# A change to a kernel

A Trainium2 kernel in raw Bass. Each change is traced through the code before it is run; then its result is given, and at the end why.

## The inputs

From the reference program:

~~~python
kernel_name = 'mk_vit_tower_cls_d1_tok_img1024_r4_1972a4'
~~~

The reference program's inputs, by name, type and shape:

~~~text
x: float32 [32, 64, 256, 4]
cls_tok: float32 [1, 1, 256]
L0_tok_Wq_w: float32 [64, 64]
L0_tok_Wq_b: float32 [64]
L0_tok_Wk_w: float32 [64, 64]
L0_tok_Wk_b: float32 [64]
L0_tok_Wv_w: float32 [64, 64]
L0_tok_Wv_b: float32 [64]
L0_tok_w_bias: float32 [256, 256]
L0_tok_out_w: float32 [256, 256]
L0_tok_out_b: float32 [256]
L0_tok_ln_g: float32 [256]
L0_tok_ln_b: float32 [256]
L0_tok_local_mask: bool [256, 256]
L0_attn_Wq: float32 [256, 256]
L0_attn_Wkv: float32 [256, 1280]
L0_attn_Wout: float32 [1024, 256]
L0_ffn_g1: float32 [256]
L0_ffn_Wq: float32 [256, 256]
L0_ffn_Wdkv: float32 [256, 128]
L0_ffn_Wuk: float32 [128, 256]
L0_ffn_Wuv: float32 [128, 256]
L0_ffn_Wo: float32 [256, 256]
L0_ffn_g2: float32 [256]
L0_ffn_gate_w: float32 [256, 8]
L0_ffn_w1: float32 [8, 256, 512]
L0_ffn_w2: float32 [8, 512, 256]
~~~

## The kernel

This version passes the check below. Parts that the changes do not touch are left out, as marked.

~~~python
from contextlib import ExitStack
import numpy as np
import concourse.bass as bass
from concourse import mybir
class Names:
    pass
F32 = mybir.dt.float32
F32R = mybir.dt.float32r
BF16 = mybir.dt.bfloat16
U8 = mybir.dt.uint8
I32 = mybir.dt.int32
U32 = mybir.dt.uint32
# ... lines 13 to 15 left out
P = 128
F, L, H = 64, 256, 4
MODEL = F * H
KT = MODEL // P
LT = L // P
SEQ = L + 1
HEADS, DK, DV = 16, 16, 64
PAIRS = HEADS // 2
GROUPS = HEADS // 4
QCOLS = L + 2
KCOLS = L + 4
NEXP, HID = 8, 512
# ... lines 28 to 37 left out
def sbuf(nc, ctx, name, shape, dt=F32):
    return ctx.enter_context(nc.sbuf_tensor(name, shape, dt))
# ... lines 40 to 42 left out
def sems(nc, ctx, *names):
    held = [nc.alloc_semaphore(n) for n in names]
    ctx.callback(release, nc, held)
    return held
# ... lines 47 to 51 left out
def load_constants(nc, v, a):
    with ExitStack() as ctx:
# ... lines 54 to 81 left out
        ps = ctx.enter_context(nc.psum_tensor("ps0", [P, 8, 512], F32))
        (zeroed, tables, ld_bd, ld_w, ld_mask, ld_bias, ld_cls, all_rows, mask_f, wb_ready, wbT, bias_split,
         cls_stats, cls_norm, cls_T, cls_Tc, cls_proj, cls_sq, cls_ss, cls_rn, cls_unit, cls_vb, cls_mul, cls_sum,
         cls_pair, cls_step, cls_v, identr, cls_lift, cls_rstd, powers, wv_high, ew_done) = sems(
# ... lines 86 to 91 left out
        def _(sp):
# ... lines 93 to 127 left out
            sp.dma_start(v.wukv[:], a.wukv).then_inc(ld_w, 16)
# ... lines 129 to 131 left out
        def _(pool):
# ... lines 133 to 139 left out
            pool.memset(v.blk4[:], 1.0).then_inc(zeroed, 1)
# ... lines 141 to 152 left out
            pool.affine_select(out=v.ident[:], in_=v.ident[:], compare_op=ALU.not_equal, fill=1.0, base=0,
                               pattern=[[-1, P]], channel_multiplier=1).then_inc(tables, 1)
# ... lines 155 to 157 left out
            pool.affine_select(out=v.causal_q[:], in_=v.causal_q[:], compare_op=ALU.is_ge, fill=MASKED, base=0,
                               pattern=[[0, 2], [-1, P]], channel_multiplier=1).then_inc(tables, 1)
            pool.affine_select(out=v.causal_k[:], in_=v.causal_k[:], compare_op=ALU.is_ge, fill=MASKED, base=1,
                               pattern=[[-1, 2], [1, P + 1]], channel_multiplier=-1).then_inc(tables, 1)
            pool.affine_select(out=onesel[:], in_=onesel[:], compare_op=ALU.not_equal, fill=1.0, base=-DK,
                               pattern=[[-32, 4]], channel_multiplier=1).then_inc(tables, 1)
            pool.affine_select(out=v.blk4[:], in_=v.blk4[:], compare_op=ALU.is_ge, fill=0.0, base=0,
                               pattern=[[-32, 4]], channel_multiplier=1).then_inc(tables, 1)
            pool.wait_ge(tables, 7)
            pool.affine_select(out=v.blk4[:], in_=v.blk4[:], compare_op=ALU.is_ge, fill=0.0, base=31,
                               pattern=[[32, 4]], channel_multiplier=-1).then_inc(tables, 1)
            pool.wait_ge(tables, 8)
            for r in range(3):
                pool.affine_select(out=mask80[:], in_=mask80[:], compare_op=ALU.not_equal, fill=1.0, base=-32 * r,
                                   pattern=[[-1, HEADS], [0, DV]], channel_multiplier=1).then_inc(tables, 1)
# ... lines 173 to 195 left out
        def _(act):
# ... lines 197 to 208 left out
            for s in range(LT):
                act.activation(v.ewT[:, s, :], ps[:, s, 0:L], ACT.Exp).then_inc(ew_done, 1)
        @block.vector
        def _(dve):
# ... lines 213 to 259 left out
            dve.tensor_tensor(qkn[:].rearrange("p (g d) -> p g d", d=DK),
                              ps[0:1, 3, :].rearrange("p (g d) -> p g d", d=DK),
                              rn[:, 0:32].unsqueeze(2).to_broadcast([1, 32, DK]), ALU.mult).then_inc(cls_unit, 1)
            dve.tensor_tensor(vn[:].rearrange("p (g d) -> p g d", d=DV),
                              ps[0:1, 4:6, :].rearrange("p a (g d) -> p (a g) d", d=DV),
                              rn[:, 32:48].unsqueeze(2).to_broadcast([1, 16, DV]), ALU.mult).then_inc(cls_unit, 1)
# ... lines 266 to 278 left out
            dve.tensor_reduce(sums[:], qkw[:].rearrange("p w (h d) -> p w h d", d=DK), AX.X, ALU.add).then_inc(cls_sum, 1)
# ... lines 280 to 332 left out
def mixer_and_attention(nc, v, a, nb):
    with ExitStack() as ctx:
# ... lines 335 to 372 left out
        vc = sbuf(nc, ctx, "vc", [P, LT, HEADS])
        V = sbuf(nc, ctx, "V", [P, 2, LT, HEADS * DV])
# ... lines 375 to 391 left out
        ps = ctx.enter_context(nc.psum_tensor("psA", [P, 8, 512], F32))
        (x_loaded, x2_ready, q_done, kv_done, eq_done, ek_done, ev_done, den_done, den_t, den_r, num_done, y_done,
         hpre_done, ln_stats, ln_rooted, ln_done, h1_done, ln2_stats, ln2_rooted, xn_done, xn_T, xT_done, xh_done,
         xl_done) = sems(
# ... lines 396 to 398 left out
        (kT_done, k_sq, cls_done, prl_done, racl_done, k_lift, k_inv, v_done, v_sq, v_ss, v_lift, v_rn, v_c,
         v_ready, p_sq, p_hi, p_ready, acl_done, qT_done, q_sq, qn_done, q_lift, q_inv) = sems(
# ... lines 401 to 403 left out
        (sim_done, relu_done, prob_done, av_done, o_copied, o_sq, o_ss, ss_done, cleared) = sems(
            nc, ctx, "sim_done", "relu_done", "prob_done", "av_done", "o_copied", "o_sq", "o_ss", "ss_done", "cleared")
        kl_done, ql_done, k_out, q_out, moved0, moved1, o_sums, sums_copied, kn_done = sems(
            nc, ctx, "kl_done", "ql_done", "k_out", "q_out", "moved0", "moved1", "o_sums", "sums_copied", "kn_done")
        (o_low, o_lift, o_rooted, o_norms, o_tanh, o_scale, sc_turned, sc_hi, sc_split, sc_spread, oT_done, out_done,
         h2_done, h2_stored, h1_kept, pool_step) = sems(
# ... lines 410 to 415 left out
        VPIECES = ((0, 0, 4), (0, 1, 5), (1, 0, 7), (1, 1, 4))
        CLS, KN, QN, SUMS = 256, 320, 352, 256
        SBANK = (7, 4)
        def need(eng, sem, n):
            if not isinstance(n, int) or n > 0:
                eng.wait_ge(sem, n)
# ... lines 422 to 492 left out
        def _(pool):
# ... lines 494 to 520 left out
            def value_scale(j, t):
                pool.wait_ge(v_rn, 2 * j + t + 1)
                pool.wait_ge(k_inv, j + 1)
                pool.tensor_tensor(vc[:, t], vrn[:, t], rk[:, t], ALU.mult).then_inc(v_c, 1)
# ... lines 525 to 549 left out
        def _(act):
            def mixer(j):
# ... lines 552 to 554 left out
                for t in range(LT):
                    act.wait_ge(kv_done, LT * j + t + 1)
                    act.activation(ekv[:, t, 0], ps[:, BK0 + t, :].rearrange("p (a n) -> p a n", a=2)[:, :, 0:P],
                                   ACT.Exp).then_inc(ek_done, 1)
# ... lines 559 to 572 left out
            def values(j, n):
                t, half, bank = VPIECES[n]
# ... lines 575 to 578 left out
                act.activation(vsq[:, n % 2], ps[:, bank, :], ACT.Square).then_inc(v_sq, 1)
# ... lines 580 to 588 left out
            def take_outputs(i, d, p):
                act.wait_ge(av_done, PAIRS * i + p + 1)
                act.activation(oTs[:, d, p], ps[:, 2 + p % 2, 0:QCOLS], ACT.Copy).then_inc(o_copied, 1)
# ... lines 592 to 652 left out
        def _(dve):
# ... lines 654 to 677 left out
            def inverses(j, hp):
                dve.wait_ge(den_t, j + 1)
                dve.reciprocal(den[:, hp], den[:, hp]).then_inc(den_r, 1)
# ... lines 681 to 707 left out
            def key_norms(j):
# ... lines 709 to 713 left out
                dve.reciprocal(rk[:], km[:]).then_inc(k_inv, 1)
# ... lines 715 to 733 left out
            def value_rows(j, e, t):
                dve.wait_ge(v_c, 2 * j + t + 1)
                dve.tensor_tensor(V[:, e, t].rearrange("p (g d) -> p g d", d=DV),
                                  Vr[:, t].rearrange("p (g d) -> p g d", d=DV),
                                  vc[:, t].unsqueeze(2).to_broadcast([P, HEADS, DV]), ALU.mult).then_inc(v_ready, 1)
            def query_norms(j, e):
# ... lines 740 to 743 left out
                dve.reciprocal(rq[:, e], qm[:]).then_inc(q_inv, 1)
# ... lines 745 to 755 left out
            def output_norms(i, d):
# ... lines 757 to 763 left out
                dve.wait_ge(o_copied, PAIRS * i + PAIRS)
# ... lines 765 to 771 left out
            def output_scale_turned(i):
                dve.wait_ge(o_scale, 3 * i + 1)
                dve.wait_ge(o_tanh, i + 1)
                for r in range(2):
                    dve.tensor_tensor(osc[:, :, 32 * r:32 * r + HEADS], oth[:], ors[:], ALU.mult).then_inc(o_scale, 1)
# ... lines 777 to 782 left out
            def scale_outputs(i, d, m):
# ... lines 784 to 786 left out
                dve.tensor_tensor(OT[:, m % 2], ps[:, 5 + 2 * (m % 2), :].rearrange("p (a n) -> p a n", a=2),
                                  oTs[:, d, 2 * m:2 * m + 2, 0:L], ALU.mult).then_inc(oT_done, 1)
# ... lines 789 to 898 left out
        def _(pe):
# ... lines 900 to 906 left out
            def mixer_keys(j, t):
                pe.matmul(ps[:, BK0 + t, :], v.ones_bf[0:96, :], v.biasr[0:96, 0:512], start=True, stop=False,
                          skip_group_check=True)
# ... lines 910 to 962 left out
            def project_values(j, n):
                t, half, bank = VPIECES[n]
# ... lines 965 to 993 left out
            def class_products(j):
                pe.wait_ge(k_lift, j + 1)
                for k in range(KT):
                    pe.matmul(ps[0:CROWS, BCLS, 0:L], v.wkc[:, k, :], xT[:, k, :], start=k == 0, stop=k == KT - 1,
                              skip_group_check=True)
# ... lines 999 to 1054 left out
            def spread_scale(i, m, more):
# ... lines 1056 to 1059 left out
                elif m >= 2:
                    pe.wait_ge(oT_done, 4 * i + m - 1)
                for p in (2 * m, 2 * m + 1):
                    bank = 5 + 2 * (m % 2)
                    pe.matmul(ps[:, bank, p % 2 * L:(p % 2 + 1) * L], v.ind48[:, p * P:(p + 1) * P], scs[:], start=True,
                              stop=True, skip_group_check=True).then_inc(sc_spread, 1)
            def project_outputs(i, m):
                pe.wait_ge(oT_done, 4 * i + m + 1)
                for p in (2 * m, 2 * m + 1):
                    for t in range(LT):
                        last = pe.matmul(ps[:, BOUT, t * MODEL:(t + 1) * MODEL], OT[:, m % 2, p % 2, t * P:(t + 1) * P],
                                         v.wout[:, p, :], start=p == 0 and t == 0, stop=p == PAIRS - 1,
                                         skip_group_check=True)
# ... lines 1073 to 1171 left out
def class_tokens(nc, v, a, nb):
    NP = PAIRS * nb
    NT = NP // P
    with ExitStack() as ctx:
# ... lines 1176 to 1192 left out
        cT = v.ccls
# ... lines 1194 to 1197 left out
        base = sbuf(nc, ctx, "b_base", [nb, MODEL])
        ps = ctx.enter_context(nc.psum_tensor("psB", [P, 8, 512], F32))
        (squared, norms_sum, norms, tanhed, scaled, unit, attn_out, h2_done, stat, y_done, ysq_done, rms, hn_done,
         hn_T, hT_done, c_done, cT_done, kv_done, v_copied, k_copied, vT_done, v_turned, spread, sc_turned,
         o_done, x_done, stored, lifted, rooted, x_clear, tables, ld_gate) = sems(
# ... lines 1203 to 1210 left out
        def _(sp):
            sp.dma_start(v.g2[:], a.g2.partition_broadcast(P)).then_inc(ld_gate, 16)
            sp.dma_start(v.gate[:], a.gate_w.rearrange("(k p) e -> p k e", p=P)).then_inc(ld_gate, 16)
            sp.wait_ge(x_done, 2)
            rows = a.bs[0:nb * SEQ].rearrange("(n s) d -> n s d", s=SEQ)[:, 0, :]
            sp.dma_start(rows, base[:]).then_inc(stored, 16)
# ... lines 1217 to 1219 left out
        def _(pool):
# ... lines 1221 to 1230 left out
            pool.iota(token_no[:, 0], pattern=[[0, LT]], base=0, channel_multiplier=SEQ).then_inc(tables, 1)
            pool.iota(token_no[:, 1:], pattern=[[SEQ, nb], [P, LT]], base=1, channel_multiplier=1).then_inc(tables, 1)
# ... lines 1233 to 1236 left out
            pool.affine_select(out=v.lower[:], in_=v.lower[:], compare_op=ALU.is_gt, fill=0.0, base=0,
                               pattern=[[1, NEXP], [-1, NEXP]], channel_multiplier=0)
            pool.affine_select(out=v.earlier[:], in_=v.earlier[:], compare_op=ALU.is_gt, fill=0.0, base=0,
                               pattern=[[1, P]], channel_multiplier=-1)
# ... lines 1241 to 1248 left out
        def _(dve):
# ... lines 1250 to 1256 left out
            dve.tensor_copy(scx[:], sc[:].unsqueeze(3).to_broadcast([P, NT, 2, P // 2])).then_inc(spread, 1)
# ... lines 1258 to 1279 left out
            dve.tensor_copy(cT[:], ps[:, 3, 0:nb]).then_inc(cT_done, 1)
            dve.wait_ge(kv_done, 1)
            dve.tensor_copy(vrow[:], ps[0:nb, 4, 0:MODEL]).then_inc(v_copied, 1)
            dve.tensor_scalar(v.kclsT[:], ps[:, 6, 0:GROUPS * nb].rearrange("p (g n) -> p g n", g=GROUPS), v.onerow[:, 0:1],
                              None, ALU.add).then_inc(k_copied, 1)
# ... lines 1285 to 1288 left out
            dve.tensor_tensor(x, ps[0:nb, 7, 0:MODEL], y[:], ALU.add).then_inc(x_done, 1)
            dve.wait_ge(x_done, 1)
            dve.tensor_tensor(base[:], x, h2c[:], ALU.add).then_inc(x_done, 1)
        @block.tensor
        def _(pe):
            pe.wait_ge(squared, 1)
            for c in range(NT):
                last = pe.matmul(ps[:, 0, 2 * c:2 * c + 2], sq[:, c * P:(c + 1) * P], v.half2[:, 0:2], start=True, stop=True,
                                 skip_group_check=True)
# ... lines 1298 to 1316 left out
            for g in range(GROUPS):
                pe.matmul(ps[:, 6, g * nb:(g + 1) * nb], v.wukp[:, g * P:(g + 1) * P], cT[:], start=True, stop=True,
                          skip_group_check=True)
            pe.matmul(ps[0:nb, 4, 0:MODEL], cT[:], v.wukv[:, MODEL:2 * MODEL], start=True, stop=True).then_inc(kv_done, 1)
# ... lines 1321 to 1328 left out
def latent_attention(nc, v, a, nb):
    with ExitStack() as ctx:
# ... lines 1331 to 1341 left out
        hn = sbuf(nc, ctx, "m_hn", [P, LT, MODEL])
        hT = sbuf(nc, ctx, "m_hT", [P, KT, L])
# ... lines 1344 to 1357 stand in the diff
        oT = sbuf(nc, ctx, "m_oT", [P, KT, L])
        x = sbuf(nc, ctx, "m_x", [P, LT, MODEL])
        base = sbuf(nc, ctx, "m_base", [P, LT, MODEL])
        pad = a.bs.shape[0] - nb * SEQ
# ... lines 1362 to 1374 left out
        both = sbuf(nc, ctx, "r_both", [P, LT, NEXP], BF16)
# ... lines 1376 to 1384 left out
        ps = ctx.enter_context(nc.psum_tensor("psC", [P, 8, 512], F32))
        (pad_done, preset, h2_loaded, vl_done, stored, ln_stats, rooted, y_done, kept, hn_done, hn_T, hT_done, lat_done,
         cT_done, k_done, k_copied, v_done, v_copied, q_done, q_copied, kcls_done, pool_step) = sems(
# ... lines 1388 to 1398 stand in the diff
            "r_lg_read", "r_rank_step", "r_ranked", "r_chosen", "r_eb_done", "r_ex_done", "r_counted", "r_placed",
            "r_slot_step", "r_gate_step", "r_slots", "r_rows_out", "r_odd_clear")
        block = ctx.enter_context(nc.Block())
        BA, BB, OB = 6, 7, 4
        LGB, CNB, FREE = 0, 1, 3 * P + 8
        def need(eng, sem, n):
            if not isinstance(n, int) or n > 0:
                eng.wait_ge(sem, n)
# ... lines 1407 to 1420 left out
        def _(sp):
# ... lines 1422 to 1425 left out
            def results(i, done):
                sp.wait_ge(base_done, done)
                sp.dma_start(bs_rows[bass.ds(i, 1)].rearrange("n (t p) d -> p (n t) d", p=P),
                             base[:]).then_inc(stored, 16)
# ... lines 1430 to 1454 left out
        def _(pool):
# ... lines 1456 to 1474 left out
            def scatter(i, d):
                first = isinstance(i, int) and i == 2
# ... lines 1477 to 1480 left out
                for t in range(1 if first else LT):
                    for s in range(2):
                        if not first or n:
                            pool.wait_ge(rows_out, 16 * n if first else sent(i - 3) + 16 * n)
# ... lines 1485 to 1489 left out
            def sample(i, d, before, behind):
# ... lines 1491 to 1495 left out
                if behind == 2:
                    roots(i + 2)
                if behind:
                    keep(i + 1, 1 - d)
            def last(i, d):
                token_root(i + 1)
                token_copy(i + 1, d)
                scatter(i + 1, 1 - d)
                token_root(i + 2)
# ... lines 1505 to 1522 stand in the diff
            roots(1)
            samples(pool, sample, last)
            pool.wait_ge(rows_out, sent(nb))
        @block.scalar
        def _(act):
# ... lines 1528 to 1530 left out
            def copy_latent(j):
                act.wait_ge(lat_done, j + 1)
                act.activation(cT[:, 1:SEQ], ps[:, BA, 0:L], ACT.Copy).then_inc(cT_done, 1)
            def copy_keys(j, d, half):
                act.wait_ge(k_done, 2 * j + half + 1)
                act.activation(kT[:, d, 2 * half:2 * half + 2, 1:1 + L],
                               ps[:, BA + half, :].rearrange("p (g n) -> p g n", g=2), ACT.Identity,
                               bias=v.onerow[:, 0:1]).then_inc(k_copied, 1)
# ... lines 1539 to 1542 left out
            def copy_values(j, d):
                act.wait_ge(v_done, j + 1)
                act.activation(V[:, d, :, :, 0:DK], ps[:, BA, :].rearrange("p (t h d) -> p t h d", t=LT, d=DK),
                               ACT.Copy).then_inc(v_copied, 1)
            def copy_output(i, g):
                act.wait_ge(pv_done, 4 * i + g + 1)
                act.activation(oa[:, g % 2, :], ps[:, OB + g % 2, 0:L], ACT.Copy).then_inc(o_copied, 1)
            def copy_turned_output(i):
# ... lines 1551 to 1560 stand in the diff
                need(act, x_done, i)
                need(act, rms, i)
                for t in range(LT):
                    act.activation(rsq[:, t], rows[:, t], ACT.Square, accum_out=ms[:, 0, t:t + 1]).then_inc(x_sq, 1)
            def copy_turned_tokens(i):
                act.wait_ge(z_turned, i)
                need(act, lg_done, i - 1)
                act.activation(zT[:], ps[:, BA, :].rearrange("p (k n) -> p k n", k=KT), ACT.Copy).then_inc(zT_done, 1)
            def gate_powers(i):
                act.wait_ge(eb_done, i - 1)
                need(act, slots, i - 2)
                act.activation(ex[:], eb[:], ACT.Exp).then_inc(ex_done, 1)
            def sample(i, d, before, behind):
# ... lines 1574 to 1577 left out
                if behind:
# ... lines 1579 to 1597 left out
                if behind:
                    copy_queries(j, e, 0)
                copy_output(i, 2)
                if behind:
# ... lines 1602 to 1610 left out
                copy_turned_tokens(i + 2)
                gate_powers(i + 3)
            token_squares(0, v.xcls)
# ... lines 1614 to 1620 stand in the diff
            copy_queries(0, 0, 1)
            samples(act, sample, last)
        @block.vector
        def _(dve):
            def norm_stats(j, d):
# ... lines 1626 to 1635 left out
                dve.reciprocal(inv[:], below[:, 0]).then_inc(ln_stats, 1)
# ... lines 1637 to 1640 left out
            def normalise(j, d):
                dve.wait_ge(rooted, j + 1)
                need(dve, kept, 2 * j)
# ... lines 1644 to 1646 left out
                need(dve, hn_T, j)
                dve.wait_ge(y_done, LT * j + LT)
                for t in range(LT):
                    dve.scalar_tensor_tensor(hn[:, t], y[:, t], scale[:, 1, t:t + 1], v.g1[:], ALU.mult,
                                             ALU.mult).then_inc(hn_done, 1)
            def class_keys(j, d):
# ... lines 1653 to 1688 stand in the diff
                dve.wait_ge(stored, 16 * i + 16)
                dve.wait_ge(kept, 2 * i + 2)
                dve.wait_ge(x_sq, LT * i + LT)
                out = ps[:, BB, :].rearrange("p (t n) -> p t n", t=LT)
                dve.tensor_tensor(x[:], out, yk[:, d], ALU.add).then_inc(x_done, 1)
                dve.tensor_tensor(base[:], out, hyk[:, d], ALU.add).then_inc(base_done, 1)
# ... lines 1695 to 1704 left out
            def read_logits(i):
                dve.wait_ge(lg_done, i)
                dve.tensor_copy(lg[:], ps[:, LGB, FREE:FREE + LT * NEXP].rearrange("p (t e) -> p t e", t=LT)).then_inc(lg_read, 1)
            def choose(i):
                r, s = 9 * i - 9, 4
                dve.wait_ge(lg_read, i)
                one_e = lg[:].unsqueeze(3).to_broadcast([P, LT, NEXP, NEXP])
                other = lg[:].unsqueeze(2).to_broadcast([P, LT, NEXP, NEXP])
# ... lines 1713 to 1716 left out
                dve.tensor_tensor(eqm[:], eqm[:], v.lower[:].unsqueeze(1).to_broadcast([P, LT, NEXP, NEXP]),
                                  ALU.mult).then_inc(rank_step, 1)
                dve.wait_ge(rank_step, r + 3)
                dve.tensor_tensor(exs[:], lg[:], mx[:].unsqueeze(2).to_broadcast([P, LT, NEXP]),
                                  ALU.subtract).then_inc(ranked, 1)
                dve.wait_ge(rank_step, r + 4)
                dve.tensor_tensor(gt[:], gt[:], eqm[:], ALU.add).then_inc(rank_step, 1)
                dve.wait_ge(rank_step, r + 5)
# ... lines 1725 to 1731 stand in the diff
                dve.tensor_scalar(sab[:, 1], rank[:], 1.0, None, ALU.is_equal).then_inc(rank_step, 1)
                dve.tensor_scalar(sab[:, 0], rank[:], 0.0, None, ALU.is_equal).then_inc(rank_step, 1)
                dve.wait_ge(ranked, i)
# ... lines 1735 to 1738 left out
            def place(i, d):
                dve.wait_ge(counted, i - 1)
                need(dve, placed, i - 2)
                cnt = ps[:, CNB, FREE:FREE + (LT + 1) * NEXP].rearrange("p (t e) -> p t e", e=NEXP)
                dve.tensor_tensor(pos[:], cnt[:, 0:LT], v.fill[:, d].unsqueeze(1).to_broadcast([P, LT, NEXP]),
                                  ALU.add).then_inc(slot_step, 1)
                dve.tensor_tensor(v.fill[:, 1 - d], cnt[:, LT], v.fill[:, d], ALU.add).then_inc(placed, 1)
            def give_slots(i, d):
                dve.wait_ge(slot_step, 3 * i - 5)
                dve.tensor_tensor(posab[:], sab[:], pos[:].unsqueeze(1).to_broadcast([P, 2, LT, NEXP]),
# ... lines 1749 to 1754 left out
                dve.reciprocal(tn[:, d, 0, :, MODEL], es[:]).then_inc(gate_step, 1)
# ... lines 1756 to 1758 left out
                dve.tensor_tensor(tn[:, d, 1, :, MODEL], ex[:], tn[:, d, 0, :, MODEL], ALU.mult).then_inc(slots, 1)
            def sample(i, d, before, behind):
                j, e = i + 1, 1 - d
# ... lines 1762 to 1769 stand in the diff
                    norm_tokens(i, e, v.xcls if before == 1 else x)
                maxima(i, 1)
                lower_queries(i, d, 1)
                if before >= 2:
                    give_slots(i, d)
                if behind:
                    last_value(j, e)
                if behind == 2:
                    norm_stats(i + 2, d)
                if before:
                    result(i - 1, e)
                maxima(i, 2, read_logits if before else None)
# ... lines 1782 to 1793 stand in the diff
                    mean_square(i)
# ... lines 1795 to 1802 stand in the diff
                choose(i + 1)
                mean_square(i + 1)
# ... lines 1805 to 1809 left out
                place(i + 3, 1 - d)
                give_slots(i + 3, 1 - d)
# ... lines 1812 to 1823 stand in the diff
            def turn(j):
                pe.wait_ge(hn_done, LT * j + LT)
                need(pe, on_done, 4 * j - 6)
# ... lines 1827 to 1836 left out
            def keys(j, half):
                pe.wait_ge(cT_done, j + 1)
                if half:
                    need(pe, on_done, 4 * j - 3)
                else:
                    need(pe, zT_done, j - 1)
                for n in range(2):
                    g = 2 * half + n
                    last = pe.matmul(ps[:, BA + half, n * L:(n + 1) * L], v.wukp[:, g * P:(g + 1) * P], cT[:, 1:SEQ],
                                     start=True, stop=True, skip_group_check=True)
                last.then_inc(k_done, 1)
            def values(j):
                pe.wait_ge(k_copied, 2 * j + 1)
                pe.wait_ge(kcls_done, 2 * j + 2)
                for t in range(LT):
                    last = pe.matmul(ps[:, BA, t * MODEL:(t + 1) * MODEL], cT[:, t * P:(t + 1) * P],
                                     v.wukv[:, MODEL:2 * MODEL], start=True, stop=True, skip_group_check=True)
# ... lines 1854 to 1860 stand in the diff
                    pe.wait_ge(k_copied, 2 * j + 2)
                else:
                    pe.wait_ge(v_copied, j + 1)
                for n in range(2):
                    g = 2 * half + n
                    for k in range(KT):
                        last = pe.matmul(ps[:, BA + half, n * L:(n + 1) * L], v.wqp[:, k, g * P:(g + 1) * P], hT[:, k, :],
                                         start=k == 0, stop=k == KT - 1, skip_group_check=True)
                last.then_inc(q_done, 1)
            def turn_tokens(i, e, behind):
                pe.wait_ge(z_done, LT * i)
                need(pe, zT_done, i - 1)
                if behind:
                    pe.wait_ge(cT_done, i + 2)
                else:
                    pe.wait_ge(on_done, min(4 * i - 2, 4 * nb))
# ... lines 1877 to 1881 left out
            def logits(i):
                pe.wait_ge(zT_done, i)
                need(pe, lg_read, i - 1)
                for t in range(LT):
                    for k in range(KT):
                        last = pe.matmul(ps[:, LGB, FREE + t * NEXP:FREE + (t + 1) * NEXP], zT[:, k, t * P:(t + 1) * P],
                                         v.gate[:, k, :], start=k == 0, stop=k == KT - 1, skip_group_check=True)
                last.then_inc(lg_done, 1)
            def counts(i):
                pe.wait_ge(chosen, i - 1)
                need(pe, placed, i - 2)
                pe.matmul(ps[:, CNB, FREE:FREE + LT * NEXP], v.earlier[:], both[:].rearrange("p t e -> p (t e)"),
                          start=True, stop=False, skip_group_check=True)
                for t in range(LT):
                    for later in range(t + 1, LT + 1):
                        c = FREE + later * NEXP
                        last = pe.matmul(ps[:, CNB, c:c + NEXP], v.ones_bf[:], both[:, t], start=False, stop=True,
                                         skip_group_check=True)
                last.then_inc(counted, 1)
            def scores(i, d, g, first=None):
                n = 4 * i + g
                if g % 2 == 0:
                    pe.wait_ge(q_copied, 2 * i + g // 2 + 1)
                    pe.wait_ge(k_copied, 2 * i + g // 2 + 1)
                if g == 0:
# ... lines 1907 to 1913 stand in the diff
                              v.causal_q[:], start=True, stop=False, skip_group_check=True)
                for t in (1, 0):
                    cols, keys_t = (slice(0, SEQ), SEQ) if t else (slice(SEQ, SEQ + 1 + P), 1 + P)
                    for h in range(4):
# ... lines 1918 to 1942 stand in the diff
                        last = pe.matmul(ps[:, h, t * L:L + t * (P + 1)], kT[rows, d, g, t * P:(t + 1) * P],
                                         qx[rows, g % 2, t * (P - 1):L], start=False, stop=True, skip_group_check=True)
                        if t and h % 2:
                            last.then_inc(t_done, 1)
            def weigh(i, d, g, more=False):
# ... lines 1948 to 1964 stand in the diff
                if g == 0:
                    need(pe, base_done, i)
# ... lines 1967 to 1972 left out
                elif g == 2:
                    pe.wait_ge(on_done, 4 * i + 1)
                elif g == 3:
                    pe.wait_ge(on_done, 4 * i + 3)
                for t in range(LT):
                    last = pe.transpose(ps[:, bank, t * P:(t + 1) * P], oa[:, g % 2, t * P:(t + 1) * P], v.ident[:])
                last.then_inc(back_done, 1)
            def turn_output(i):
                pe.wait_ge(on_done, 4 * i + 4)
# ... lines 1982 to 1985 left out
                last.then_inc(on_turned, 1)
            def output(i):
                pe.wait_ge(oT_done, i + 1)
# ... lines 1989 to 1992 left out
                last.then_inc(wo_done, 1)
            def sample(i, d, before, behind):
# ... lines 1995 to 2023 left out
                weigh(i, d, 1, behind > 0)
                if behind:
# ... lines 2026 to 2029 left out
                turn_back(i, 0, behind > 0)
                if behind:
# ... lines 2032 to 2034 left out
                if behind:
# ... lines 2036 to 2038 left out
                lowered_scores(i, d, 3)
                turn_back(i, 1, behind > 0)
# ... lines 2041 to 2047 stand in the diff
                turn_tokens(i + 1, d, 0)
                turn_back(i, 3, False)
# ... lines 2050 to 2065 left out
def load_experts(nc, v, a):
    with ExitStack() as ctx:
# ... lines 2068 to 2084 left out
        w_loaded = sems(nc, ctx, *[f"w_loaded{n}" for n in range(NST)])
        hi_done, lo_done, idle_clear, misc = sems(nc, ctx, "w_hi", "w_lo", "idle_clear", "d_misc")
        step, tails, cleared = sems(nc, ctx, "p_step", "p_tails", "p_cleared")
        block = ctx.enter_context(nc.Block())
        parts = [(v.w1h, v.w1l, e) for e in range(NEXP)] + [(v.w2h, v.w2l, e) for e in range(NEXP)]
        fill = v.fill[0:1, v.last_fill]
# ... lines 2091 to 2119 left out
        def _(pool):
            pool.memset(v.zeros[:], 0.0).then_inc(misc, 1)
            pool.iota(last_no[:], pattern=[[0, 1]], base=v.out_rows - P, channel_multiplier=1).then_inc(misc, 1)
# ... lines 2123 to 2129 left out
            pool.affine_select(out=v.upto[:], in_=v.upto[:], compare_op=ALU.is_ge, fill=0.0, base=0,
                               pattern=[[1, NEXP], [-1, NEXP]], channel_multiplier=0).then_inc(misc, 1)
            pool.affine_select(out=v.identd[:], in_=v.identd[:], compare_op=ALU.not_equal, fill=1.0, base=0,
                               pattern=[[-1, P]], channel_multiplier=1)
        @block.vector
        def _(dve):
            dve.tensor_copy(tail[:], fill).then_inc(tails, 1)
            dve.wait_ge(misc, 6)
            dve.tensor_tensor(rows[:], fill, v.region[0:1, :], ALU.subtract).then_inc(step, 1)
# ... lines 2139 to 2153 left out
            dve.tensor_tensor(past[:], b[:].unsqueeze(2).to_broadcast([1, n_tab, NEXP]),
                              ends[:].unsqueeze(1).to_broadcast([1, n_tab, NEXP]), ALU.is_ge).then_inc(step, 1)
# ... lines 2156 to 2168 left out
def experts(nc, v, out):
    with ExitStack() as ctx:
# ... lines 2171 to 2175 left out
        S = sbuf(nc, ctx, "e_S", [P, 2, HID])
# ... lines 2177 to 2180 left out
        ps = ctx.enter_context(nc.psum_tensor("psE", [P, 8, 512], F32))
        x_loaded = sems(nc, ctx, *[f"e_x{d}" for d in range(XD)])
        x_T, x_hi, x_lo, hid_done, silu_done, s_T, s_hi, s_lo, w2_done, y_done, y_free, added0, added1 = sems(
# ... lines 2184 to 2343 left out
def merge(nc, v, out):
    with ExitStack() as ctx:
# ... lines 2346 to 2348 left out
        loaded = sems(nc, ctx, *[f"f_in{n}" for n in range(ND)])
        stored = sems(nc, ctx, *[f"f_st{n}" for n in range(ND)])
        summed, = sems(nc, ctx, "f_sum")
# ... lines 2352 to 2387 left out
        v.wukv = sbuf(nc, ctx, "wukv", [P, 2 * MODEL])
# ... lines 2389 to 2401 left out
        v.blk4 = sbuf(nc, ctx, "blk4", [P, 4])
# ... lines 2403 to 2422 left out
        v.earlier = sbuf(nc, ctx, "earlier", [P, P], BF16)
# ... lines 2424 to 2428 left out
    nb = a.x.shape[0]
# ... lines 2430 to 2444 left out
        v.fill = sbuf(nc, ctx, "fill", [P, 2, NEXP])
# ... lines 2446 to 2478 left out
    nb = g["x"].shape[0]
# ... lines 2480 to 2507 left out
    a.wukv = args["wukv"]
# ... lines 2509 to 2522 left out
~~~

## The check

Each version is built for the chip and then run in the instruction-level simulator with its race detector on. The run must end, and the outputs must be finite and agree with the reference within bounds. A version can fail by a data race, a semaphore race, a deadlock, NaN or inf, wrong values, a read of memory that it has not written, or a refusal by the build. The simulator fills memory that was never written with NaN and refuses most reads of bytes that still belong to an earlier tile. The race detector takes semaphore waits and drains, with what follows from them, as order. Queue order serves between TensorE's matmuls and transposes, except in the row-tile case below; on another engine it does not order a compute instruction's write after an earlier compute instruction's read, whatever the distance. It also counts as data races, when nothing orders them, two engines on one PSUM bank and 32-partition quadrant, reads included; two matmuls from different row tiles of one tiling mode into one bank and quadrant; and two Pool instructions in which different Q7 cores both read or both write the same 16 partitions, the cores being counted from each operand's start partition. A wait on an engine's compute instruction covers its earlier compute instructions. Most reads of SBUF or PSUM bytes last written under another tensor's name are refused, padding included.

## Change 1, to the kernel above

~~~diff
--- before.py
+++ after.py
@@ -1344,14 +1344,15 @@
         cT = sbuf(nc, ctx, "m_cT", [P, SEQ])
         qT = sbuf(nc, ctx, "m_qT", [P, 2, GROUPS, L])
         kT = sbuf(nc, ctx, "m_kT", [P, 2, GROUPS, KCOLS])
-        kb = sbuf(nc, ctx, "m_kb", [P, 2, GROUPS, 4])
         V = sbuf(nc, ctx, "m_V", [P, 2, LT, HEADS, 32])
-        vc = sbuf(nc, ctx, "m_vc", [4, 2, GROUPS, P])
-        own = sbuf(nc, ctx, "m_own", [4, GROUPS, 4])
+        vlast = sbuf(nc, ctx, "m_vlast", [P, 2, HEADS, DK + 1])
+        own = sbuf(nc, ctx, "m_own", [P, GROUPS, 4])
+        ownp = sbuf(nc, ctx, "m_ownp", [P, GROUPS, 4])
+        add = sbuf(nc, ctx, "m_add", [P, 2, LT, 4, DK + 1])
+        ow = sbuf(nc, ctx, "m_ow", [P, 2, LT, 4, DK + 1])
         nm = sbuf(nc, ctx, "m_nm", [P, LT, 4, 32])
         qx = sbuf(nc, ctx, "m_qx", [P, 2, L])
         PT = sbuf(nc, ctx, "m_PT", [P, 2, 4, 3 * P + 1])
-        pcT = sbuf(nc, ctx, "m_pcT", [4, 2, 1])
         oa = sbuf(nc, ctx, "m_oa", [P, 2, L])
         rec = sbuf(nc, ctx, "m_rec", [P, 2, LT, 4])
         on = sbuf(nc, ctx, "m_on", [P, LT, MODEL])
@@ -1388,11 +1389,11 @@
             nc, ctx, "m_pad_done", "m_preset", "m_h2_loaded", "m_vl_done", "m_stored", "m_ln_stats", "m_rooted",
             "m_y_done", "m_kept", "m_hn_done", "m_hn_T", "m_hT_done", "m_lat_done", "m_cT_done", "m_k_done",
             "m_k_copied", "m_v_done", "m_v_copied", "m_q_done", "m_q_copied", "m_kcls_done", "m_pool_step")
-        (s_done, max_done, nm_done, qx_done, t_done, kb_done, exp_done, vc_ready, pv_done, o_copied, back_done, rec_done,
-         on_done, on_turned, oT_done, wo_done, x_done, base_done) = sems(
-            nc, ctx, "m_s_done", "m_max_done", "m_nm_done", "m_qx_done", "m_t_done", "m_kb_done", "m_exp_done",
-            "m_vc_ready", "m_pv_done", "m_o_copied", "m_back_done", "m_rec_done", "m_on_done", "m_on_turned",
-            "m_oT_done", "m_wo_done", "m_x_done", "m_base_done")
+        (s_done, max_done, nm_done, qx_done, t_done, own_done, own_exp, exp_done, vl_ready, pv_done, o_copied, back_done,
+         rec_done, on_done, on_turned, oT_done, wo_done, x_done, base_done, add_done, ow_done) = sems(
+            nc, ctx, "m_s_done", "m_max_done", "m_nm_done", "m_qx_done", "m_t_done", "m_own_done", "m_own_exp", "m_exp_done",
+            "m_vl_ready", "m_pv_done", "m_o_copied", "m_back_done", "m_rec_done", "m_on_done", "m_on_turned",
+            "m_oT_done", "m_wo_done", "m_x_done", "m_base_done", "m_add_done", "m_ow_done")
         (x_sq, rms, r_rooted, z_done, z_copied, z_turned, zT_done, lg_done, lg_read, rank_step, ranked, chosen, eb_done,
          ex_done, counted, placed, slot_step, gate_step, slots, rows_out, odd_clear) = sems(
             nc, ctx, "r_x_sq", "r_rms", "r_rooted", "r_z_done", "r_z_copied", "r_z_turned", "r_zT_done", "r_lg_done",
@@ -1505,18 +1506,13 @@
                 token_copy(i + 2, 1 - d)
                 scatter(i + 2, d)
                 scatter(i + 3, 1 - d)
-            pool.memset(vc[:], 0.0).then_inc(preset, 1)
             pool.memset(V[:], 0.0).then_inc(preset, 1)
-            pool.wait_ge(preset, 2)
-            pool.affine_select(out=vc[:], in_=vc[:], compare_op=ALU.not_equal, fill=1.0, base=-DK,
-                               pattern=[[0, 2], [0, GROUPS], [1, P]], channel_multiplier=-32).then_inc(preset, 1)
+            pool.wait_ge(preset, 1)
             pool.memset(V[:, :, :, :, DK:DK + 1], 1.0).then_inc(preset, 1)
             pool.memset(nm[:], 0.0).then_inc(preset, 1)
             pool.memset(both[:], 0.0).then_inc(preset, 1)
-            pool.memset(own[:], 0.0).then_inc(preset, 1)
-            pool.wait_ge(preset, 7)
-            pool.affine_select(out=own[:], in_=own[:], compare_op=ALU.not_equal, fill=1.0, base=0,
-                               pattern=[[0, GROUPS], [-1, 4]], channel_multiplier=1).then_inc(preset, 1)
+            pool.memset(vlast[:, :, :, DK:DK + 1], 1.0).then_inc(preset, 1)
+            pool.memset(add[:], 0.0).then_inc(preset, 1)
             pool.memset(zrow[:], 0.0).then_inc(pad_done, 1)
             roots(0)
             keep(0, 0)
@@ -1551,10 +1547,10 @@
                 act.wait_ge(on_turned, i + 1)
                 act.activation(oT[:], ps[:, BB, :].rearrange("p (k n) -> p k n", k=KT), ACT.Copy).then_inc(oT_done, 1)
             def powers(i, g):
+                act.wait_ge(own_done, 4 * i + g + 1)
+                act.activation(ownp[:, g], own[:, g], ACT.Exp).then_inc(own_exp, 1)
                 for b in range(2):
                     act.wait_ge(t_done, 2 * (4 * i + g) + b + 1)
-                    if b:
-                        act.activation(pcT[:, g % 2, :], ps[0:4, 3, FREE:FREE + 1], ACT.Exp).then_inc(exp_done, 1)
                     act.activation(PT[:, g % 2, 2 * b:2 * b + 2, :], ps[:, 2 * b:2 * b + 2, 0:3 * P + 1],
                                    ACT.Exp).then_inc(exp_done, 1)
             def token_squares(i, rows):
@@ -1614,7 +1610,7 @@
             copy_turned(0)
             copy_latent(0)
             copy_keys(0, 0, 0)
-            act.wait_ge(preset, 5)
+            act.wait_ge(preset, 2)
             copy_values(0, 0)
             copy_queries(0, 0, 0)
             copy_keys(0, 0, 1)
@@ -1653,36 +1649,39 @@
                 dve.tensor_copy(kT[:, d, :, 0], v.kclsT[:, :, bass.ds(j, 1)].rearrange("p a b -> p (a b)")).then_inc(kcls_done, 1)
                 need(dve, k_done, 2 * j)
                 dve.tensor_copy(cT[:, 0:1], v.ccls[:, bass.ds(j, 1)]).then_inc(kcls_done, 1)
-            def last_key(j, d):
-                dve.wait_ge(k_copied, 2 * j + 2)
-                dve.tensor_tensor(kb[:, d], kT[:, d, :, L:SEQ].to_broadcast([P, GROUPS, 4]),
-                                  v.blk4[:].unsqueeze(1).to_broadcast([P, GROUPS, 4]), ALU.mult).then_inc(kb_done, 1)
             def last_value(j, d):
                 dve.wait_ge(vl_done, j + 1)
-                need(dve, pv_done, 4 * j - 4)
-                dve.tensor_tensor(vc[:, d].rearrange("q g (h r) -> q (g h) r", r=32)[:, :, 0:DK],
-                                  ps[0:4, OB + 1, L:2 * L].rearrange("q (n d) -> q n d", d=DK),
-                                  own[:].rearrange("q g h -> q (g h)").unsqueeze(2).to_broadcast([4, HEADS, DK]),
-                                  ALU.mult).then_inc(vc_ready, 1)
+                dve.tensor_copy(vlast[:, d, :, 0:DK],
+                                ps[:, OB + 1, L:2 * L].rearrange("p (n d) -> p n d", d=DK)).then_inc(vl_ready, 1)
             def maxima(i, g, first=None):
-                dve.wait_ge(s_done, 4 * i + g + 1)
-                for t in range(LT):
-                    if t and first:
+                n = 4 * i + g
+                for t in (1, 0):
+                    dve.wait_ge(s_done, LT * n + LT - t)
+                    if t == 0 and first:
                         first(i)
                     cols = slice(0, SEQ) if t else slice(SEQ, SEQ + 1 + P)
                     dve.tensor_reduce(nm[:, t, :, DK], ps[:, 0:4, cols], AX.X, ALU.max,
                                       negate=True).then_inc(max_done, 1)
+                dve.wait_ge(max_done, LT * n + 1)
+                dve.tensor_tensor(own[:, g], ps[:, 0:4, L], nm[:, 1, :, DK], ALU.add).then_inc(own_done, 1)
             def lower_queries(i, d, g):
                 dve.wait_ge(nm_done, 4 * i + g + 1)
                 dve.tensor_tensor(qx[:, g % 2], ps[:, OB + g % 2, L:2 * L], qT[:, d, g], ALU.add).then_inc(qx_done, 1)
-            def divide(i, g):
+            def divide(i, d, g):
                 bank = (BB, BA, BB, BB)[g]
-                dve.wait_ge(back_done, 4 * i + g + 1)
-                out = ps[:, bank, 0:L].rearrange("p (t h r) -> p t h r", t=LT, h=4)
-                dve.reciprocal(rec[:, g % 2], out[:, :, :, DK]).then_inc(rec_done, 1)
-                dve.wait_ge(rec_done, 4 * i + g + 1)
+                n = 4 * i + g
+                dve.wait_ge(own_exp, n + 1)
+                dve.tensor_tensor(add[:, g % 2, 1], vlast[:, d, 4 * g:4 * g + 4],
+                                  ownp[:, g].unsqueeze(2).to_broadcast([P, 4, DK + 1]), ALU.mult).then_inc(add_done, 1)
+                dve.wait_ge(back_done, n + 1)
+                dve.wait_ge(add_done, n + 1)
+                out = ps[:, bank, 0:L].rearrange("p (t h r) -> p t h r", t=LT, h=4)[:, :, :, 0:DK + 1]
+                dve.tensor_tensor(ow[:, g % 2], out, add[:, g % 2], ALU.add).then_inc(ow_done, 1)
+                dve.wait_ge(ow_done, n + 1)
+                dve.reciprocal(rec[:, g % 2], ow[:, g % 2, :, :, DK]).then_inc(rec_done, 1)
+                dve.wait_ge(rec_done, n + 1)
                 dve.tensor_tensor(on[:, :, 4 * DK * g:4 * DK * (g + 1)].rearrange("p t (h d) -> p t h d", h=4),
-                                  out[:, :, :, 0:DK], rec[:, g % 2].unsqueeze(3).to_broadcast([P, LT, 4, DK]),
+                                  ow[:, g % 2, :, :, 0:DK], rec[:, g % 2].unsqueeze(3).to_broadcast([P, LT, 4, DK]),
                                   ALU.mult).then_inc(on_done, 1)
             def result(i, d):
                 dve.wait_ge(wo_done, i + 1)
@@ -1725,7 +1724,6 @@
                 dve.tensor_reduce(rank[:], gt[:], AX.X, ALU.add).then_inc(rank_step, 1)
                 dve.wait_ge(rank_step, r + 6)
                 if isinstance(i, int) and i == 1:
-                    dve.wait_ge(preset, 6)
                     dve.tensor_scalar(both[0:nb, 0], rank[0:nb, 0], 2.0, None, ALU.is_lt).then_inc(chosen, 1)
                 else:
                     dve.tensor_scalar(both[:], rank[:], 2.0, None, ALU.is_lt).then_inc(chosen, 1)
@@ -1762,8 +1760,8 @@
                 maxima(i, 0, (lambda i: place(i, d)) if before >= 2 else None)
                 lower_queries(i, d, 0)
                 if before:
-                    divide(i - 1, 2)
-                    divide(i - 1, 3)
+                    divide(i - 1, e, 2)
+                    divide(i - 1, e, 3)
                 if behind:
                     class_keys(j, e)
                 if before:
@@ -1782,12 +1780,10 @@
                 lower_queries(i, d, 2)
                 if before:
                     choose(i)
-                divide(i, 0)
+                divide(i, d, 0)
                 maxima(i, 3)
                 lower_queries(i, d, 3)
-                divide(i, 1)
-                if behind:
-                    last_key(j, e)
+                divide(i, d, 1)
                 if behind == 2:
                     normalise(i + 2, d)
                 if before:
@@ -1795,8 +1791,8 @@
             def last(i, d):
                 place(i + 1, 1 - d)
                 norm_tokens(i + 1, d, x)
-                divide(i, 2)
-                divide(i, 3)
+                divide(i, d, 2)
+                divide(i, d, 3)
                 give_slots(i + 1, 1 - d)
                 result(i, d)
                 read_logits(i + 1)
@@ -1812,12 +1808,11 @@
             mean_square(0)
             norm_stats(0, 0)
             normalise(0, 0)
-            dve.wait_ge(preset, 8)
+            dve.wait_ge(preset, 6)
             class_keys(0, 0)
             last_value(0, 0)
             norm_stats(1, 1)
             normalise(1, 1)
-            last_key(0, 0)
             samples(dve, sample, last)
         @block.tensor
         def _(pe):
@@ -1854,7 +1849,7 @@
                 last.then_inc(v_done, 1)
             def last_values(j):
                 pe.wait_ge(cT_done, j + 1)
-                pe.matmul(ps[0:4, OB + 1, L:2 * L], cT[:, L:SEQ].to_broadcast([P, 4]), v.wukv[:, MODEL:2 * MODEL],
+                pe.matmul(ps[:, OB + 1, L:2 * L], cT[:, SEQ - P:SEQ], v.wukv[:, MODEL:2 * MODEL],
                           start=True, stop=True, skip_group_check=True).then_inc(vl_done, 1)
             def queries(j, half):
                 if half:
@@ -1907,7 +1902,7 @@
                     pe.wait_ge(kcls_done, 2 * i + 2)
                 for h in range(4):
                     if h % 2 == 0:
-                        need(pe, exp_done, 3 * n - 2 + h)
+                        need(pe, exp_done, 2 * n - 1 + h // 2)
                     if h == 0 and first:
                         first(i)
                     pe.matmul(ps[:, h, P + 1:3 * P + 3].rearrange("p (a n) -> p a n", a=2)[:, :, 0:P], v.ident_bf[:],
@@ -1918,25 +1913,22 @@
                         rows = slice(32 * h, 32 * h + 32)
                         last = pe.matmul(ps[:, h, cols], qT[rows, d, g, t * P:(t + 1) * P], kT[rows, d, g, 0:keys_t],
                                          start=False, stop=True, skip_group_check=True)
-                last.then_inc(s_done, 1)
+                    last.then_inc(s_done, 1)
             def turn_maxima(i, g):
                 n = 4 * i + g
-                pe.wait_ge(max_done, LT * n + LT)
                 need(pe, o_copied, n - 1)
-                for t in range(LT):
+                for t in (1, 0):
+                    pe.wait_ge(max_done, LT * n + LT - t)
                     last = pe.transpose(ps[:, OB + g % 2, L + t * P:L + (t + 1) * P],
                                         nm[:, t].rearrange("p h r -> p (h r)"), v.ident[:])
                 last.then_inc(nm_done, 1)
             def mask_keys(i, g):
+                pe.wait_ge(own_done, 4 * i + g + 1)
                 for h in range(4):
                     pe.matmul(ps[:, h, :].rearrange("p (a n) -> p a n", a=2)[:, :, 0:P + 1], v.ident_bf[:], v.causal_k[:],
                               start=True, stop=False, skip_group_check=True)
             def lowered_scores(i, d, g):
                 pe.wait_ge(qx_done, 4 * i + g + 1)
-                if g == 0:
-                    pe.wait_ge(kb_done, i + 1)
-                pe.matmul(ps[0:4, 3, FREE:FREE + 1], kb[:, d, g, :], qx[:, g % 2, L - 1:L], start=False, stop=True,
-                          skip_group_check=True)
                 for t in range(LT):
                     for h in range(4):
                         rows = slice(32 * h, 32 * h + 32)
@@ -1948,17 +1940,15 @@
                 n = 4 * i + g
                 if g == 0:
                     pe.wait_ge(v_copied, i + 1)
-                    pe.wait_ge(vc_ready, i + 1)
                 if g == 1 and more:
-                    pe.wait_ge(vc_ready, i + 2)
-                pe.wait_ge(exp_done, 3 * n + 3)
+                    pe.wait_ge(vl_ready, i + 2)
+                pe.wait_ge(exp_done, 2 * n + 2)
                 for t in range(LT):
                     for h in range(4):
-                        pe.matmul(ps[32 * h:32 * h + 32, OB + g % 2, t * (P - 1):L], V[:, d, t, 4 * g + h, :],
-                                  PT[:, g % 2, h, t * L:L + t * (P + 1)], start=t == 0, stop=False,
-                                  skip_group_check=True)
-                pe.matmul(ps[:, OB + g % 2, L - 1:L], vc[:, d, g, :], pcT[:, g % 2, :], start=False, stop=True,
-                          skip_group_check=True).then_inc(pv_done, 1)
+                        last = pe.matmul(ps[32 * h:32 * h + 32, OB + g % 2, t * (P - 1):L], V[:, d, t, 4 * g + h, :],
+                                         PT[:, g % 2, h, t * L:L + t * (P + 1)], start=t == 0, stop=t == LT - 1,
+                                         skip_group_check=True)
+                last.then_inc(pv_done, 1)
             def turn_back(i, g, more):
                 pe.wait_ge(o_copied, 4 * i + g + 1)
                 bank = (BB, BA, BB, BB)[g]
@@ -2041,7 +2031,7 @@
                 if behind:
                     queries(j, 1)
             def last(i, d):
-                pe.wait_ge(exp_done, 12 * nb)
+                pe.wait_ge(exp_done, 8 * nb)
                 counts(i + 1)
                 weigh(i, d, 3)
                 turn_back(i, 2, False)
~~~

### Trace

1. Hunks, in order:
- Buffers: `kb`, `vc`, `pcT` go. `vlast`, `ownp`, `add`, `ow` arrive, and `own` becomes [P, GROUPS, 4].
- Semaphores: `kb_done` and `vc_ready` go. `own_done`, `own_exp`, `vl_ready`, `add_done`, `ow_done` arrive.
- Pool presets: 8 increments of `preset` become 6.
- `powers`: an exp of `own` into `ownp`. The exp of PSUM bank 3 at `FREE` is gone, so `exp_done` counts 2 per group instead of 3.
- Prologue on act: `preset` 5 becomes 2.
- DVE: `last_key` is gone. `last_value`, `maxima` and `divide` are rewritten, and the prologue wait becomes 6.
- PE: `last_values` fills 128 partitions. `scores` increments `s_done` once per t. `turn_maxima` goes t=1 then t=0. `mask_keys` waits on `own_done`. `weigh` and `lowered_scores` lose the last-key matmuls.

2. Buffers. `add` and `ow` each hold 2·2·4·17 = 272 fp32 per partition (1088 bytes), and `vlast` holds 2·16·17 = 544 (2176 bytes). The growth is small, partly offset by the removals. The full total is left out.

3. Presets. The increments are: V zero 1, V ones 2, `nm` 3, `both` 4, `vlast` ones 5, `add` 6. Act needs V complete, and `act.wait_ge(preset, 2)` covers it. DVE waits for 6 before `samples`, so the removed wait in `choose` for `both` is covered by that earlier one. V ones follows V zero by `pool.wait_ge(preset, 1)`. The columns of `vlast` that the memset skips are written by `last_value` before `divide` reads them.

4. `exp_done`. Group n adds 2, so after n groups it is 2n. In `scores`, h=0 asks 2n-1, the first half of group n-1 (banks 0 and 1), and h=2 asks 2n, the second half. For n=1 that is 1 and 2. `weigh` asks 2n+2 and the tail asks 8·nb, both equal to the totals. These counts agree.

5. Arithmetic of the last key. Columns 129..256 of each bank get the causal mask for t=1, so column L=256 is key 256, visible only to query row 127. `own` is that score plus `nm[:, 1, :, DK]`, the negated maximum. Its exp is 0 except in row 127, and it multiplies `vlast`, whose row 127 is `cT` column 256 (`SEQ - P` = 129, plus 127). The ones column carries the denominator. Shapes are [P,4] and [P,4,17], and each tensor_tensor has at most one PSUM input, as the Trainium skill requires. The values are right.

6. Does a new DVE chain lack a wait? `own` waits `max_done` 2n+1, which is the t=1 reduce, now issued first. In `divide`, add → ow → rec → on are joined by `add_done`, `ow_done` and `rec_done`, each n+1. A later overwrite of `vlast[:, d]` in `last_value` follows the `add_done` wait of the `divide` that read it. Group n+2 overwrites `add` after `ow_done` of n was waited on. Act's overwrite of `ownp` follows `own_done`, which DVE raises after the `add_done` wait of the earlier sample. All ordered.

7. Does `mask_keys` overwrite scores still being read? `own` is issued after both reduces and its increment covers them, so `pe.wait_ge(own_done, 4 * i + g + 1)` holds PE until banks 0 to 3 are free of DVE. That side holds.

8. Is the front side as safe, where `scores` hands banks over? `last.then_inc(s_done, 1)` now stands inside `for t in (1, 0)`. Trip one, n=0: t=1 issues matmuls into `ps[:, h, 0:257]` for h=0..3, and the fourth raises `s_done` to 1. PE then goes straight into t=0 with `cols` 257..386 of the same `ps[:, h, ...]`, with no wait in the loop. These matmuls raise `s_done` to 2.

9. DVE in `maxima(0, 0)`: t=1 waits `s_done` ≥ 2·0+2-1 = 1, then runs `tensor_reduce` on `ps[:, 0:4, 0:257]`. That reads banks 0, 1, 2 and 3 on all partitions. A fp32 row of 386 columns is 1544 bytes, inside one 2 KiB bank, so columns 0..256 and 257..385 share the bank. Earlier, the single `s_done` came after both t passes, so no PE write was outstanding.

10. Is anything ordering the t=0 matmuls against this reduce? The wait on 1 covers the t=1 matmuls and those before them, not the four that follow. PE waits for DVE only later: `turn_maxima` on `max_done` and `mask_keys` on `own_done`. So PE writes banks 0 to 3 while DVE reads them. The Trainium skill states that two engines on one bank and quadrant collide even at disjoint columns.

11. A middle group, n=5: the t=1 reduce waits for 11 and the t=0 matmuls end at 12, with the same gap. The last group is alike. The callbacks sit in the gap too: `first(i)` runs `place` or `read_logits` between the reduces, reading banks 1 or 0 at column 392 onwards after the wait for t=1 only (and their own counters). That adds to the same conflict.

12. `turn_maxima` split by t: the t=1 transpose reads `nm[:, 1]` while DVE may write `nm[:, 0]`. These are different SBUF bytes, and the transposes go to banks 4 and 5, so no clash arises there.

13. Could a deadlock or build refusal come first? PE waits `max_done` and `own_done`, DVE waits `s_done`, which PE raises unconditionally, and act's `own_done` wait precedes `t_done`, which needs only PE. No cycle shows. The new operands are legal: `last_values` has 128 stationary columns and 256 output columns.

14. Weighing: the values and counters are right, and the one fault is the early `s_done` increment. It lets DVE read banks 0 to 3 while t=0 scores are still being written into them, unordered in every group from the first. The forecast is a data race of the PSUM bank kind.

Verdict before the run: it fails with a data race (chance of passing: 4 in 100).

### Result

The version failed with a data race.

~~~text
PsumBankConflict: PSUM bank conflict (core 0): DVE READ(psC) and the earlier PE WRITE(psC) both use PSUM bank 0, partitions 0-31, and nothing orders them: the earlier instruction is PE instruction #6022 and engine DVE is only synchronized with PE instructions through #6021.
Prior Instruction I-5911 :  PE Matmult out=[dt.float32@psC_set+257:[[4096, 128], [1, 129]]] in=[dt.float32@m_kT_set:[[2080, 32], [1, 129]], dt.float32@m_qT_set:[[2048, 32], [1, 128]]] start_tensor_calc=False stop_tensor_calc=True tile_size=(32, 128) tile_position=(0, 0) 
Current Instruction I-4485 : DVE TensorReduce wait:S[m_s_done]>=1 out=[dt.float32@m_nm_set+144:[[256, 128], [32, 4]]] in=[dt.float32@psC_set:[[4096, 128], [512, 4], [1, 257]]] op=AluOpType.max axis=AxisListType.X negate=True  update:S[m_max_done]++1
~~~

## Trying a fix

Steps 8 to 10 found this: the message's DVE TensorReduce waits on `m_s_done` >= 1 and reads columns 0 to 256, while the unordered PE Matmult I-5911 writes bank 0 from column 257, partitions 0-31. One increment after both passes must release both reduces.

~~~diff
--- before.py
+++ after.py
@@ -1657,5 +1657,5 @@
                 n = 4 * i + g
                 for t in (1, 0):
-                    dve.wait_ge(s_done, LT * n + LT - t)
+                    dve.wait_ge(s_done, n + 1)
                     if t == 0 and first:
                         first(i)
@@ -1914,5 +1914,5 @@
                         last = pe.matmul(ps[:, h, cols], qT[rows, d, g, t * P:(t + 1) * P], kT[rows, d, g, 0:keys_t],
                                          start=False, stop=True, skip_group_check=True)
-                    last.then_inc(s_done, 1)
+                last.then_inc(s_done, 1)
             def turn_maxima(i, g):
                 n = 4 * i + g
~~~

With one `s_done` per group and a wait for `n + 1`, all score matmuls precede both reduces, the callbacks between them and `own`; `mask_keys` still waits for `own_done`. The count must match on both sides, and it does. The remaining risk is a left-out matmul into banks 0 to 3 between `turn_maxima` and `mask_keys`, which the later `own` read could meet. A pass is likely. Chance of passing: 86 in 100.

The patched version passed the check.

The run confirms that one `s_done` increment per group and a wait for `n + 1` close the race; no hunk was run alone, and the patched version was not run on a chip. The patch cures the fault and gives up the overlap of the t=1 reduce with the t=0 matmuls. "must" is too strong: the old increments with a wait for `LT * n + LT` would also order them. I-5911 writes 128 partitions; "partitions 0-31" is the conflict's quadrant.

## Why change 1 failed

Two engines on one PSUM bank and quadrant need an order between them even at disjoint columns; the check counts this, and the Trainium skill's PSUM page has the same rule. In the kernel before the change the increment followed both t passes, so the reduces came after every score matmul.

A chip would be harmed when the two overlap: that page reports `PSUM_COLLISION` and mostly wrong read data even at disjoint columns. No chip run is shown.

The trace in hindsight. The forecast was right. Steps 8 to 10 decided it.

Step 8 is false in "`cols` 257..386": `slice(SEQ, SEQ + 1 + P)` ends at column 385, and the message shows 129 columns from 257.

Step 11 is false in "after the wait for t=1 only": in the failing `maxima`, the wait for 2n+2 stands before `first(i)`, so `first` runs after the t=0 matmuls and adds no conflict.

Step 13 is false in "`t_done`, which needs only PE": `lowered_scores` waits for `qx_done` from DVE. Its "which PE raises unconditionally" is false too: from n=1 on, `scores` waits for `exp_done` from act before it can raise `s_done`.

The patched version settles the doubts of steps 3 to 7 and 12 for the check, since those lines stay. Step 2's space total rests on left-out lines, yet the version was built.

To carry over. When one semaphore increment per group of matmuls is split so that a reader can start sooner, check whether the matmuls still to come write the same PSUM banks and quadrants, since disjoint columns do not separate them.
